# A change to a kernel

A Trainium2 kernel in Tile for eight cores. Each change is traced through the code before it is run; then its result is given, and at the end why.

## The reference

~~~python
import numpy as np
import jax
import jax.numpy as jnp
def _softmax(x, axis=-1):
    return jax.nn.softmax(x, axis=axis)
def _gelu(x):
    return jax.nn.gelu(x, approximate=True)
def _silu(x):
    return jax.nn.silu(x)
def _sigmoid(x):
    return jax.nn.sigmoid(x)
def _layernorm(x, axis=-1, eps=1e-05):
    m = jnp.mean(x, axis=axis, keepdims=True)
    v = jnp.var(x, axis=axis, keepdims=True)
    return (x - m) / jnp.sqrt(v + eps)
def _scatter_add(tgt, idx, src, axis=0):
    return tgt.at[idx].add(src)
def _segment_sum(src, seg, n):
    return jax.ops.segment_sum(src, seg, n)
kernel_name = 'mk_adj_resnorm_d2_adj_r2_957858'
def setup_float32(seed: int=0):
    np.random.seed(seed)
    _w = jnp.asarray
    def _rec_inputs():
        import jax
        import jax.numpy as jnp
        _gk = jax.random.key(0)
        x = -0.000125 + 0.9999 * jax.random.normal(jax.random.fold_in(_gk, 1), (16, 512, 512), jnp.float32)
        _a = jax.random.bernoulli(jax.random.fold_in(_gk, 2), 0.00390625, (16, 512, 512))
        _a = jnp.logical_or(_a, jnp.swapaxes(_a, -1, -2))
        _a = jnp.logical_or(_a, jnp.eye(512, dtype=bool))
        _af = _a.astype(jnp.float32)
        _af = _af * jax.random.uniform(jax.random.fold_in(_gk, 3), (16, 512, 512), jnp.float32, 0.05, 0.999994)
        adj = _af
        return (x, adj)
    x, adj = _rec_inputs()
    def _L0_gnn_setup():
        import jax, jax.numpy as jnp
        import numpy as np
        B, N, H, E = (64, 256, 512, 4)
        BN_EPS = 1e-05
        key = jax.random.key(0)
        ks = jax.random.split(key, 6)
        x = jax.random.normal(ks[0], (B, N, H), dtype=jnp.float32)
        adj = jax.random.uniform(ks[1], (B, N, N), dtype=jnp.float32)
        stdv = 1.0 / np.sqrt(H)
        expert_w = jax.random.uniform(ks[2], (E, H, H), minval=-stdv, maxval=stdv, dtype=jnp.float32)
        r_std = 1.0 / np.sqrt(H)
        router_w = jax.random.uniform(ks[3], (H, E), minval=-r_std, maxval=r_std, dtype=jnp.float32)
        router_b = jax.random.uniform(ks[4], (E,), minval=-r_std, maxval=r_std, dtype=jnp.float32)
        bn_gamma = jnp.ones((E, H), dtype=jnp.float32)
        bn_beta = jnp.zeros((E, H), dtype=jnp.float32)
        return {'x': x, 'adj': adj, 'router_w': router_w, 'router_b': router_b, 'expert_w': expert_w, 'bn_gamma': bn_gamma, 'bn_beta': bn_beta}
    _L0_gnn_all = _L0_gnn_setup()
    _L0_gnn_in = {k: v for k, v in _L0_gnn_all.items() if k in ('router_w', 'router_b', 'expert_w', 'bn_gamma', 'bn_beta')}
    del _L0_gnn_all
    def _L1_gnn_setup():
        import jax, jax.numpy as jnp
        import numpy as np
        NUM_HEADS = 16
        key = jax.random.key(0)
        ks = jax.random.split(key, 7)
        B, N, D = (16, 256, 512)
        return {'x': jax.random.normal(ks[0], (B, N, D), dtype=jnp.float32), 'spatial_encoding': jax.random.normal(ks[1], (B, N, N), dtype=jnp.float32), 'edge_encoding': jax.random.normal(ks[2], (B, N, N), dtype=jnp.float32), 'Wq': jax.random.normal(ks[3], (D, D), dtype=jnp.float32) * D ** (-0.5), 'Wk': jax.random.normal(ks[4], (D, D), dtype=jnp.float32) * D ** (-0.5), 'Wv': jax.random.normal(ks[5], (D, D), dtype=jnp.float32) * D ** (-0.5), 'Wo': jax.random.normal(ks[6], (D, D), dtype=jnp.float32) * D ** (-0.5)}
    _L1_gnn_all = _L1_gnn_setup()
    _L1_gnn_in = {k: v for k, v in _L1_gnn_all.items() if k in ('Wq', 'Wk', 'Wv', 'Wo')}
    del _L1_gnn_all
    return {'x': x, 'adj': adj, 'L0_gnn_router_w': _L0_gnn_in['router_w'], 'L0_gnn_router_b': _L0_gnn_in['router_b'], 'L0_gnn_expert_w': _L0_gnn_in['expert_w'], 'L0_gnn_bn_gamma': _L0_gnn_in['bn_gamma'], 'L0_gnn_bn_beta': _L0_gnn_in['bn_beta'], 'L1_gnn_Wq': _L1_gnn_in['Wq'], 'L1_gnn_Wk': _L1_gnn_in['Wk'], 'L1_gnn_Wv': _L1_gnn_in['Wv'], 'L1_gnn_Wo': _L1_gnn_in['Wo']}
def reference_float32(x, adj, L0_gnn_router_w, L0_gnn_router_b, L0_gnn_expert_w, L0_gnn_bn_gamma, L0_gnn_bn_beta, L1_gnn_Wq, L1_gnn_Wk, L1_gnn_Wv, L1_gnn_Wo):
    import jax
    import jax.numpy as jnp
    def _L0_gnn_ref(x, adj, router_w, router_b, expert_w, bn_gamma, bn_beta):
        import jax, jax.numpy as jnp
        import numpy as np
        B, N, H, E = (64, 256, 512, 4)
        BN_EPS = 1e-05
        scores = x.mean(axis=1) @ router_w + router_b
        top1 = jnp.argmax(scores, axis=-1)
        n_exp = expert_w.shape[0]
        W = expert_w[top1]
        support = jnp.einsum('bnh,bhk->bnk', x, W)
        out = jnp.einsum('bnm,bmk->bnk', adj, support)
        s = jax.ops.segment_sum(out.sum(axis=1), top1, num_segments=n_exp)
        ss = jax.ops.segment_sum((out * out).sum(axis=1), top1, num_segments=n_exp)
        cnt = jax.ops.segment_sum(jnp.ones_like(top1, dtype=out.dtype), top1, num_segments=n_exp) * out.shape[1]
        cnt = jnp.maximum(cnt, 1.0)[:, None]
        mean = s / cnt
        var = ss / cnt - mean * mean
        m = mean[top1][:, None, :]
        inv = jax.lax.rsqrt(var[top1][:, None, :] + BN_EPS)
        y = (out - m) * inv * bn_gamma[top1][:, None, :] + bn_beta[top1][:, None, :]
        return jax.nn.relu(y)
    def _L1_gnn_ref(x, spatial_encoding, edge_encoding, Wq, Wk, Wv, Wo):
        import jax, jax.numpy as jnp
        import numpy as np
        NUM_HEADS = 16
        B, N, D = x.shape
        H = NUM_HEADS
        hd = D // H
        scale = D ** (-0.5)
        def split_heads(t):
            return t.reshape(B, N, H, hd).transpose(0, 2, 1, 3)
        q = split_heads(x @ Wq.T)
        k = split_heads(x @ Wk.T)
        v = split_heads(x @ Wv.T)
        bias = (spatial_encoding + edge_encoding)[:, None]
        a = jnp.einsum('bhnd,bhmd->bhnm', q, k) * scale + bias
        row_nonzero = jnp.any(a != 0, axis=-1, keepdims=True)
        a = jnp.where(row_nonzero, a, -jnp.inf)
        p = jax.nn.softmax(a, axis=-1)
        p = jnp.where(jnp.isnan(p), 0.0, p)
        o = jnp.einsum('bhnm,bhmd->bhnd', p, v)
        o = o.transpose(0, 2, 1, 3).reshape(B, N, D)
        return o @ Wo.T
    x = _layernorm(x + _L0_gnn_ref(x, adj, L0_gnn_router_w, L0_gnn_router_b, L0_gnn_expert_w, L0_gnn_bn_gamma, L0_gnn_bn_beta), axis=-1)
    x = _layernorm(x + _L1_gnn_ref(x, adj, adj, L1_gnn_Wq, L1_gnn_Wk, L1_gnn_Wv, L1_gnn_Wo), axis=-1)
    return x
_drawn_inputs = setup_float32
def setup_float32(seed=0):
    import zlib
    import numpy as np
    out = dict(_drawn_inputs(seed))
    spreads = {'L0_gnn_bn_gamma': (1.0, 0.2), 'L0_gnn_bn_beta': (0.0, 0.1)}
    factors = {'L1_gnn_Wq': 3.478, 'L1_gnn_Wk': 3.484}
    for name, (base, spread) in spreads.items():
        noise = np.random.default_rng([zlib.crc32(name.encode()), seed]).standard_normal(out[name].shape)
        drawn = base * np.exp(spread * noise) if base else spread * noise
        out[name] = jnp.asarray(drawn.astype(out[name].dtype))
    for name, factor in factors.items():
        out[name] = (out[name] * factor).astype(out[name].dtype)
    return out
def setup_inputs():
    return {k: jnp.asarray(v).astype(jnp.bfloat16) for k, v in setup_float32(0).items()}
def reference(**inputs):
    out = reference_float32(**{k: v.astype(jnp.float32) for k, v in inputs.items()})
    return jax.tree.map(lambda v: v.astype(jnp.bfloat16), out)
~~~

## The kernel

This version passes the check below. Parts that the changes do not touch are left out, as marked.

~~~python
import contextlib
from collections import deque
import numpy as np
import concourse.bass as bass
from concourse import mybir
from concourse.kernels.custom_comms.operand import get_peer_info
from concourse.libnrt import ArmIdentity
F32 = mybir.dt.float32
BF16 = mybir.dt.bfloat16
I32 = mybir.dt.int32
AF = mybir.ActivationFunctionType
ALU = mybir.AluOpType
# ... lines 13 to 18 left out
NB = 2
N = 512
D = 512
T = 4
# ... lines 23 to 27 left out
LMID = 20.0
# ... lines 29 to 37 left out
def kernel(tc, ins, outs):
# ... lines 39 to 41 left out
    ident_np = np.eye(128, dtype=np.float32)
    sel_np = np.zeros((128, 16), np.float32)
# ... lines 44 to 47 left out
    sel_np[:, 10:14] = np.arange(4)[None, :]
# ... lines 49 to 54 left out
    with contextlib.ExitStack() as st:
        cp = st.enter_context(tc.sbuf_pool(name="const", bufs=1))
        wp = st.enter_context(tc.sbuf_pool(name="work", bufs=1))
        pp = st.enter_context(tc.sbuf_pool(name="probs", bufs=2))
        sp = st.enter_context(tc.sbuf_pool(name="small", bufs=2))
        ps = st.enter_context(tc.psum_pool(name="ps", bufs=5))
        po = st.enter_context(tc.psum_pool(name="po", bufs=2))
        pf = st.enter_context(tc.psum_pool(name="pf", bufs=1))
        def bank(dt=F32):
            return ps.tile([128, 512 if dt == F32 else 1024], dt, name="s", tag="s")
        def olbank(dt=F32):
            return po.tile([128, 512 if dt == F32 else 1024], dt, name="ol", tag="ol")
        def fbank():
            return pf.tile([128, 512], F32, name="f", tag="f")
        ms = contextlib.ExitStack()
        st.enter_context(ms)
        ms.enter_context(tc.manual_schedule(engines={PE, ACT, DVE, SP}))
        nc.scalar.preload_act_table_set("natural_log_exp_and_others")
        xn = [wp.tile([128, T, D], BF16, name=f"xn{b}", tag=f"A{b}") for b in range(NB)]
        an = [wp.tile([128, T, N], BF16, name=f"an{b}", tag=f"B{b}") for b in range(NB)]
# ... lines 75 to 80 left out
        def load_w(w):
            wraw[w] = wp.tile([128, T, D], BF16, name=f"raw{w}", tag=f"R{w}")
            nc.sync.dma_start(out=wraw[w][:], in_=ins[f"L1_gnn_{w}"][:, :].rearrange("(t p) h -> p t h", p=128))
        nc.scalar.dma_start(out=identf[:], in_=ident_d[:, :])
        for b in range(NB):
            xv = x[b].rearrange("(t p) d -> p t d", p=128)
            av_ = adj[b].rearrange("(t p) m -> p t m", p=128)
            for dst, src in ((an[b], av_), (xn[b], xv)):
                if b == 0:
                    for i in range(2):
                        nc.sync.dma_start(out=dst[:, 2 * i : 2 * i + 2, :], in_=src[:, 2 * i : 2 * i + 2, :])
                else:
                    nc.sync.dma_start(out=dst[:], in_=src)
        for w in ("Wq", "Wk", "Wv"):
# ... lines 95 to 102 left out
        def warm_pe(n):
            w = fbank()
            for _ in range(n):
                nc.tensor.matmul(w[:], lhsT=warm[:, 0:128], rhs=warm[:], start=True, stop=True)
        warm_pe(6)
        ones_f = cp.tile([128, 128], F32, name="ones_f")
        nc.vector.memset(ones_f[:], 1.0)
        ones32 = cp.tile([128, 32], BF16, name="ones32")
        nc.vector.memset(ones32[:], 1.0)
        inv_d = cp.tile([128, 1], BF16, name="inv_d")
        nc.vector.memset(inv_d[:], 1.0 / D)
        eps = cp.tile([128, 1], F32, name="eps")
        nc.vector.memset(eps[:], LN_EPS)
        identb = cp.tile([128, 128], BF16, name="identb")
# ... lines 117 to 129 stand in the diff
        xs = cp.tile([128, NB, T], F32, name="xs")
        sc = cp.tile([1, NB, NE], F32, name="sc")
        oh1 = cp.tile([1, NB, NE], F32, name="oh1")
        oh = cp.tile([128, NB, NE], F32, name="oh")
        idx = cp.tile([1, NB], I32, name="idx")
        iota = self32[:, 10:14]
        def transpose4(src, outs_, t_outer):
            order = [(t, h) for t in range(T) for h in range(T)] if t_outer else [(t, h) for h in range(T) for t in range(T)]
            for t, h in order:
                nc.tensor.transpose(
                    outs_[h][:, t * 128 : (t + 1) * 128], src[:, t, h * 128 : (h + 1) * 128], identb[:]
                )
        def x_transpose(b):
            tps = [bank(BF16), olbank(BF16), olbank(BF16), bank(BF16)]
            transpose4(xn[b], tps, False)
            for h in range(T):
                nc.scalar.activation(xT[b][:, h, :], tps[h][:, 0:512], AF.Copy, accum_out=xs[:, b, h : h + 1])
        def adj_transpose(b):
            tps = [bank(BF16), olbank(BF16), bank(BF16), olbank(BF16)]
            transpose4(an[b], tps, b == 0)
            for m in range(T):
                if m % 2 and b == 0:
                    nc.scalar.activation(aT[b][:, m, :], tps[m][:, 0:512], AF.Copy)
                else:
                    nc.vector.tensor_copy(aT[b][:, m, :], tps[m][:, 0:512])
        def route(b):
            spm = fbank()
# ... lines 157 to 160 left out
            nc.vector.scalar_tensor_tensor(
                sc[:, b, :], spm[0:1, 0:NE], 1.0 / N, rbb[0:1, :], op0=ALU.mult, op1=ALU.add
            )
            mx = sp.tile([1, 1], F32, name="mx")
            nc.vector.tensor_reduce(mx[:], sc[:, b, :], axis=AX.X, op=ALU.max)
            pen = sp.tile([1, NE], F32, name="pen")
            nc.vector.tensor_scalar(pen[:], sc[:, b, :], mx[:], 4.0, op0=ALU.is_lt, op1=ALU.mult)
            nc.vector.tensor_tensor(pen[:], pen[:], iota[0:1, :], op=ALU.add)
            mi = sp.tile([1, 1], F32, name="mi")
# ... lines 170 to 178 left out
        def agg(b, hs=range(T), extra_dve=None):
            for h in hs:
                tps = bank()
# ... lines 182 to 189 left out
        def expert(b, extra_act=None, extra_dve=None):
            for k in range(T):
                ops = bank()
# ... lines 193 to 197 left out
                bs = sp.tile([128, 6], F32, name="bs")
                nc.vector.bn_stats(bs[:], ops[:])
                nc.vector.bn_aggr(ST[:, b, k, :], bs[:])
                nc.scalar.activation(oT[b][:, k, :], ops[:], AF.Copy)
# ... lines 202 to 205 left out
        rsw = {w: cp.tile([128, T], F32, name=f"rs{w}") for w in ("Wq", "Wk", "Wv")}
        def row_mean(w, t):
            junk = sp.tile([128, D], BF16, name="junk")
            nc.scalar.activation(junk[:], wraw[w][:, t, :], AF.Copy, scale=1.0 / D, accum_out=rsw[w][:, t : t + 1])
# ... lines 210 to 212 left out
        lacc = cp.tile([128, 256], F32, name="lacc")
        nc.gpsimd.memset(lacc[:], 0.0)
        aq = [wp.tile([128, 7, 1, N], BF16, name=f"aq{b}", tag=f"G{3 + b}") for b in range(NB)]
        def adj_square(b):
            for m in range(T):
                nc.gpsimd.tensor_tensor(aq[b][:, m, 0, :], aT[b][:, m, :], aT[b][:, m, :], op=ALU.mult)
        def adj_guard():
            f = fbank()
            for b in range(NB):
                for m in range(T):
                    for t in range(T):
                        nc.tensor.matmul(
                            f[:, b * T + t : b * T + t + 1], lhsT=aq[b][:, m, 0, t * 128 : (t + 1) * 128],
                            rhs=ones32[:, 0:1], start=b == 0 and m == 0 and t == 0,
                            stop=b == NB - 1 and m == T - 1 and t == T - 1,
                        )
            arow = cp.tile([128, 2 * T], F32, name="arow")
            nc.vector.tensor_copy(arow[:], f[:, 0 : 2 * T])
            nc.vector.tensor_scalar(goodp[:, 0 : 2 * T], arow[:], ADJ2, None, op0=ALU.is_le)
            nc.vector.scalar_tensor_tensor(
                goodp[:, 0 : 2 * T], arow[:], 0.0, goodp[:, 0 : 2 * T], op0=ALU.is_gt, op1=ALU.mult
            )
        def exp_adj(b):
            for h in range(2):
                nc.scalar.activation(eT[b][:, 2 * h : 2 * h + 2], aT[b][:, 2 * h : 2 * h + 2], AF.Exp, scale=2.0)
# ... lines 238 to 248 left out
        for t in range(T):
            row_mean("Wq", t)
        agg(1, range(0, 2), extra_dve=lambda h: center("Wq", h))
        route(1)
        exp_adj(1)
        agg(1, range(2, 4), extra_dve=lambda h: center("Wq", h))
        for t in range(T):
            row_mean("Wk", t)
        def gsel_compute():
            gps = olbank(BF16)
            nc.tensor.transpose(gps[:, 0:32], gb[:], identb[0:32, 0:32])
            nc.vector.tensor_copy(gbT[:], gps[:, 0:32].rearrange("p (a e t) -> p a e t", a=2, e=NE))
            for b in range(NB):
                gtmp = sp.tile([128, 2, T, NE], F32, name="gtmp")
                nc.vector.tensor_tensor(
                    gtmp[:],
                    gbT[:].rearrange("p a e t -> p a t e"),
                    oh[:, b, :].unsqueeze(1).unsqueeze(1).to_broadcast([128, 2, T, NE]),
                    op=ALU.mult,
                )
                nc.vector.tensor_reduce(gsel[:, :, b, :], gtmp[:], axis=AX.X, op=ALU.add)
        gbT = cp.tile([128, 2, NE, T], F32, name="gbT")
        gsel = cp.tile([128, 2, NB, T], F32, name="gsel")
        ohp = fbank()
# ... lines 273 to 277 left out
        nc.vector.tensor_scalar(ohs[:], oh[0:16, 0, :], self32[0:16, 8:9], None, op0=ALU.mult)
        nc.vector.scalar_tensor_tensor(ohs[:], oh[0:16, 1, :], self32[0:16, 9:10], ohs[:], op0=ALU.mult, op1=ALU.add)
# ... lines 280 to 284 left out
        expert(0, extra_act=lambda k: row_mean("Wv", k), extra_dve=lambda k: center("Wk", k))
        expert(1, extra_dve=lambda k: k < 1 and center("Wv", k))
        wT = {w: wp.tile([128, T, D], BF16, name=f"wT{w}") for w in ("Wq", "Wk", "Wv", "Wo")}
        def transpose_w(w, act=(1, 3), tiles=range(T)):
            for h in tiles:
                tp = bank(BF16)
                for t in range(T):
                    nc.tensor.transpose(tp[:, t * 128 : (t + 1) * 128], wraw[w][:, t, h * 128 : (h + 1) * 128], identb[:])
                if h in act:
                    nc.scalar.activation(wT[w][:, h, :], tp[:, 0:512], AF.Copy)
                else:
                    nc.vector.tensor_copy(wT[w][:, h, :], tp[:, 0:512])
        transpose_w("Wo", act=range(T))
        sq = cp.tile([128, NB, T], F32, name="sq")
        nc.vector.tensor_tensor(sq[:], ST[:, :, :, 0], ST[:, :, :, 0], op=ALU.mult)
        nc.vector.tensor_tensor(ST[:, :, :, 1], ST[:, :, :, 1], sq[:], op=ALU.add)
        sps = fbank()
# ... lines 302 to 308 left out
            cc.wait_inc(recv, inc, acquire=[sta[:]])
        match = cp.tile([128, NB], F32, name="match")
        mtmp = cp.tile([128, NB, NE], F32, name="mtmp")
        nc.vector.tensor_tensor(
            mtmp[:], oh[:], oha[:].unsqueeze(1).to_broadcast([128, NB, NE]), op=ALU.mult
        )
        nc.vector.tensor_reduce(match[:], mtmp[:], axis=AX.X, op=ALU.add)
        transpose_w("Wq")
        cps = olbank()
        nc.tensor.matmul(cps[:, 0:NB], lhsT=ones_f[:], rhs=match[:], start=True, stop=True)
# ... lines 319 to 325 stand in the diff
        nc.vector.reciprocal(rcnt[:], cnt[:])
        nc.vector.tensor_tensor(match[:], match[:], rcnt[:], op=ALU.mult)
        selm = cp.tile([128, NB, 8], F32, name="selm")
        nc.vector.tensor_tensor(
# ... lines 330 to 338 stand in the diff
        mean = cp.tile([128, NB, T], F32, name="mean")
        nc.vector.tensor_copy(mean[:], mv[:, :, :, 0])
        nc.vector.tensor_tensor(m2[:], mv[:, :, :, 0], mean[:], op=ALU.mult)
        nc.vector.tensor_tensor(m2[:], mv[:, :, :, 1], m2[:], op=ALU.subtract)
        av = cp.tile([128, NB, T], F32, name="av")
        bv = cp.tile([128, NB, T], F32, name="bv")
        rsqrt_eps(av[:], m2[:])
# ... lines 346 to 352 stand in the diff
        oTn = [wp.tile([128, T, N], BF16, name=f"oTn{b}", tag=["RWq", "RWk"][b]) for b in range(NB)]
        zT = [wp.tile([128, T, N], BF16, name=f"zT{b}", tag=f"F{b}") for b in range(NB)]
        zs = [wp.tile([128, T, N], BF16, name=f"zs{b}", tag=f"C{b}") for b in range(NB)]
        qT = [wp.tile([128, T, N], BF16, name=f"qT{b}", tag=f"A{b}") for b in range(NB)]
        kT = [wp.tile([128, T, N], BF16, name=f"kT{b}", tag=f"B{b}") for b in range(NB)]
        V = [wp.tile([128, T, D], BF16, name=f"V{b}", tag=f"D{b}") for b in range(NB)]
        rstd = [cp.tile([128, T], F32, name=f"rstd{b}") for b in range(NB)]
        zq = {}
        ys = {}
# ... lines 362 to 381 stand in the diff
            mz = f[:, 0 : 2 * T].rearrange("p (t i) -> p t i", i=2)
            mc = mzs[b] = cp.tile([128, T], F32, name=f"mz{b}")
            nc.vector.tensor_copy(mc[:], mz[:, :, 0])
# ... lines 385 to 392 stand in the diff
                    f[:, t * 128 : (t + 1) * 128], rstd[b][:, t : t + 1].to_broadcast([128, 128]), identf[:]
                )
        def bcast_post(b, f):
            nc.vector.tensor_copy(rbc[b], f[:])
        def zscale(b):
            for k in range(T):
                nc.gpsimd.tensor_tensor(zs[b][:, k, :], zT[b][:, k, :], rbc[b], op=ALU.mult)
        def qk_mm(b, d, w, f):
            for h in range(T):
                nc.tensor.matmul(
                    f[:], lhsT=wT[w][:, h, d * 128 : (d + 1) * 128], rhs=zT[b][:, h, :], start=h == 0, stop=h == T - 1
                )
        def qk_post(b, d, w, f, rb=None, n=slice(0, N)):
            dst = qT if w == "Wq" else kT
            nc.vector.tensor_tensor(dst[b][:, d, n], f[:, n], (rbc[b] if rb is None else rb)[:, n], op=ALU.mult)
        def v_mm(b, t, f):
            for h in range(T):
                nc.tensor.matmul(
                    f[:], lhsT=zT[b][:, h, t * 128 : (t + 1) * 128], rhs=wT["Wv"][:, h, :], start=h == 0, stop=h == T - 1
                )
        def v_post(b, t, f):
            nc.vector.tensor_scalar(V[b][:, t, :], f[:], rstd[b][:, t : t + 1], None, op0=ALU.mult)
        def wo_mm(b, t, f, ds=range(T), first=True, last=True):
            for d in ds:
                nc.tensor.matmul(
                    f[:], lhsT=oTn[b][:, d, t * 128 : (t + 1) * 128], rhs=wT["Wo"][:, d, :],
                    start=first and d == ds[0], stop=False if not last else d == ds[-1],
# ... lines 420 to 426 left out
        lnv = {}
        def ln_copy(b, t, f):
            z2 = lnv[b, t] = sp.tile([128, D], F32, name="z2"), sp.tile([128, 3], F32, name="mvt")
            nc.vector.tensor_copy(z2[0][:], f[:])
        def ln_stats(b, t, src=None):
            z2, mvt = lnv[b, t]
            bs = sp.tile([128, 6], F32, name="lbs")
            nc.vector.bn_stats(bs[:], z2[:])
            nc.vector.bn_aggr(mvt[:, 0:2], bs[:])
        def ln_act(b, t):
            mvt = lnv[b, t][1]
            rsqrt_eps(mvt[:, 2:3], mvt[:, 1:2])
        def ln_out(b, t):
            z2, mvt = lnv.pop((b, t))
            nc.vector.tensor_scalar(
                ob[b][:, t, :], z2[:], mvt[:, 0:1], mvt[:, 2:3], op0=ALU.subtract, op1=ALU.mult
            )
        outv = out[:, :, :].rearrange("(r b) (t p) c -> b p r t c", b=NB, p=128)
        def send(i, cc, recv=None):
# ... lines 446 to 456 left out
                    cc.wait_entry_barrier(synchronizes=[g[:]])
                    cc.wait_inc(recv, total, acquire=[g[:]])
                else:
                    info = get_peer_info(arm.pa, root)
                    cc.remote_dma(
                        g[:, r - 1].rearrange("p t c -> p (t c)"),
                        ob[b][:, t0 : t0 + nt, :].rearrange("p t c -> p (t c)"),
                        remote_sem=recv, pid=info.peer_pid, routing_id=info.peer_routing_id,
                        dma_engine_mask=info.peer_dma_mask,
                    )
# ... lines 467 to 506 stand in the diff
                for m0 in range(0, T, 512 // nw):
                    groups.append((b, n0, nw, q, range(m0, m0 + 512 // nw)))
        p2s, ols = {}, {}
        def scores(g):
            b, n0, nw, q, ms = groups[g]
            tiles = [bank() for _ in range(4)]
            for i, m in enumerate(ms):
                for j in range(4):
                    nc.tensor.matmul(
                        tiles[j][:, i * nw : (i + 1) * nw],
                        lhsT=kT[b][32 * j : 32 * j + 32, q, m * 128 : (m + 1) * 128],
                        rhs=qT[b][32 * j : 32 * j + 32, q, n0 : n0 + nw],
# ... lines 519 to 521 left out
        def probs(g, tiles):
            b, n0, nw, q, ms = groups[g]
            nm = len(ms)
            p = pp.tile([128, 4, nm, nw], BF16, name="p", bufs=2)
            p2 = pp.tile([128, 4, nm, nw], BF16, name="p2", bufs=3)
            for j in range(4):
                nc.scalar.activation(
                    p[:, j], tiles[j][:].rearrange("p (a n) -> p a n", a=nm), AF.Exp, scale=float(D) ** -0.5
                )
                if j % 2:
                    for i in range(0, nm, 2):
                        nc.vector.tensor_tensor(
                            p2[:, j - 1 : j + 1, i : i + 2], p[:, j - 1 : j + 1, i : i + 2],
                            eT[b][:, ms[0] + i : ms[0] + i + 2, n0 : n0 + nw].unsqueeze(1).to_broadcast([128, 2, 2, nw]),
                            op=ALU.mult,
# ... lines 537 to 542 stand in the diff
            if ms[0] == 0:
                ols[b, n0, q] = olbank()
            ol = ols[b, n0, q]
            p2 = p2s.pop(g)
            for i, m in enumerate(ms):
                for j in range(4):
                    h = 4 * q + j
                    nc.tensor.matmul(
                        ol[32 * j : 32 * j + 32, 0:nw], lhsT=V[b][:, m, h * 32 : h * 32 + 32], rhs=p2[:, j, i, :],
                        start=m == 0, stop=False,
                    )
                for j in range(4):
                    nc.tensor.matmul(
# ... lines 556 to 580 stand in the diff
        def flag_send(cc):
            lmx = sp.tile([128, 2], F32, name="lmx")
            nc.vector.tensor_reduce(lmx[:, 0:1], lacc[:], axis=AX.X, op=ALU.max)
            nc.vector.tensor_tensor(late, late, late, op=ALU.mult)
            nc.vector.tensor_reduce(lmx[:, 1:2], late, axis=AX.X, op=ALU.max)
            nc.vector.tensor_scalar(goodp[:, NG - 2 : NG - 1], lmx[:, 0:1], LDEV**4, None, op0=ALU.is_le)
            nc.vector.tensor_scalar(goodp[:, NG - 1 : NG], lmx[:, 1:2], LDEV**2, None, op0=ALU.is_le)
            f = fbank()
            nc.tensor.matmul(f[0:1, 0 : NG], lhsT=ones_f[:, 0:1], rhs=goodp[:], start=True, stop=True)
            nc.vector.tensor_copy(flag[:], f[0:1, 0 : NG])
# ... lines 591 to 593 left out
        def flag_recv(cc, inc):
            cc.wait_inc(cc.sems[len(G)], inc, acquire=[flags[:]])
            total = sp.tile([1, 1], F32, name="total")
            nc.vector.tensor_reduce(total[:], flags[:].rearrange("p r f -> p (r f)"), axis=AX.X, op=ALU.add)
            nc.vector.tensor_scalar(nbad[:], total[:], -1.0, 8.0 * 128 * (NG), op0=ALU.mult, op1=ALU.add)
        def slow_path():
            scale = float(D) ** -0.5
            for b in range(NB):
                ad = wp.tile([128, T, N], BF16, name=f"ad{b}", tag=f"eT{b}")
                nc.sync.dma_start(out=ad[:], in_=adj[b].rearrange("(t p) m -> p t m", p=128))
                for t in range(T):
                    rows = slice(t * 128, (t + 1) * 128)
                    for q in range(T):
                        ol = olbank()
                        for j in range(4):
                            h = 4 * q + j
                            sps_ = bank()
# ... lines 611 to 614 left out
                            a = sp.tile([128, N], F32, name="slow_a", tag="z2")
                            nc.vector.scalar_tensor_tensor(
                                a[:], sps_[:], 0.5 * scale, ad[:, t, :], op0=ALU.mult, op1=ALU.add
                            )
                            mm = sp.tile([128, 4], F32, name="slow_m")
                            nc.vector.tensor_reduce(mm[:, 0:1], a[:], axis=AX.X, op=ALU.max)
                            nc.vector.tensor_reduce(mm[:, 1:2], a[:], axis=AX.X, op=ALU.min)
                            nc.vector.tensor_scalar(mm[:, 2:3], mm[:, 0:1], 0.0, None, op0=ALU.is_gt)
                            nc.vector.scalar_tensor_tensor(
                                mm[:, 2:3], mm[:, 1:2], 0.0, mm[:, 2:3], op0=ALU.is_lt, op1=ALU.max
                            )
                            nc.vector.tensor_scalar(mm[:, 1:2], mm[:, 0:1], -2.0, None, op0=ALU.mult)
                            nc.scalar.activation(a[:], a[:], AF.Exp, scale=2.0, bias=mm[:, 1:2], accum_out=mm[:, 3:4])
                            nc.vector.reciprocal(mm[:, 3:4], mm[:, 3:4])
                            nc.vector.tensor_tensor(mm[:, 3:4], mm[:, 3:4], mm[:, 2:3], op=ALU.mult)
                            pn = sp.tile([128, N], BF16, name="slow_p", tag="y", bufs=4)
                            nc.vector.tensor_scalar(pn[:], a[:], mm[:, 3:4], None, op0=ALU.mult)
                            pt = bank(BF16)
# ... lines 633 to 636 left out
                            pT = sp.tile([128, N], BF16, name="slow_pT", tag="junk")
                            nc.scalar.activation(pT[:], pt[:, 0:512], AF.Copy)
                            for m in range(T):
                                nc.tensor.matmul(
                                    ol[32 * j : 32 * j + 32, 0:128], lhsT=V[b][:, m, h * 32 : h * 32 + 32],
                                    rhs=pT[:, m * 128 : (m + 1) * 128], start=m == 0, stop=m == T - 1,
                                )
                        nc.vector.tensor_copy(oTn[b][:, q, rows], ol[:, 0:128])
                for t in range(T):
                    f = fbank()
                    res_mm(b, t, f)
                    wo_mm(b, t, f, first=False)
                    ln_copy(b, t, f)
                    ln_stats(b, t)
                    ln_act(b, t)
                    ln_out(b, t)
            for first, count in ((0, 2), (2, 3)):
                with tc.collective(
                    replica_groups=GROUPS, shared_outs=[g[:] for g in G[first : first + count]], sems=count,
                    alternate_barrier_sems=True,
                ) as cc:
                    for i in range(count):
# ... lines 659 to 728 stand in the diff
                    G.append(wp.tile([128, 7, nt, D], BF16, name=f"G{i}"))
                cc = col.enter_context(
                    tc.collective(
                        replica_groups=GROUPS, shared_outs=[*(g_[:] for g_ in G), flags[:]], sems=len(G) + 1,
                        alternate_barrier_sems=True,
# ... lines 734 to 764 stand in the diff
        ln_act(1, 3)
        ln_out(1, 3)
        flag_inc = flag_send(cc)
        send(4, cc)
        flag_recv(cc, flag_inc)
        col.close()
        ms.close()
        bad = nc.values_load(nbad[:], min_val=0, max_val=8 * 128 * (NG))
        with tc.If(bad > 0):
            slow_path()
~~~

## The check

Each version is built for the chip and then run in the instruction-level simulator with its race detector on. The run must end, and the outputs must be finite and agree with the reference within bounds. A version can fail by a data race, a semaphore race, a deadlock, NaN or inf, wrong values, a read of memory that it has not written, or a refusal by the build. The simulator fills memory that was never written with NaN and refuses most reads of bytes that still belong to an earlier tile. Tile gives a tile its slot at its first write; tiles of one tag take their slots in the order in which the code first writes them, while other ready work may be reordered; a deadlock over slots is found when the kernel is built.

## Change 1, to the kernel above

~~~diff
--- before.py
+++ after.py
@@ -117,13 +117,17 @@
         nc.vector.tensor_copy(identb[:], identf[:])
         rwf = cp.tile([128, T, NE], F32, name="rwf")
         nc.vector.tensor_copy(rwf[:], rwb[:])
+        def rsqrt_ln(dst, src):
+            nc.scalar.activation(dst, src, AF.Ln, bias=eps[:])
+        def rsqrt_exp(dst):
+            nc.scalar.activation(dst, dst, AF.Exp, scale=-0.5)
         def rsqrt_eps(dst, src):
-            nc.scalar.activation(dst, src, AF.Ln, bias=eps[:])
-            nc.scalar.activation(dst, dst, AF.Exp, scale=-0.5)
+            rsqrt_ln(dst, src)
+            rsqrt_exp(dst)
         xT = [wp.tile([128, T, N], BF16, name=f"xT{b}", tag=f"X{b}") for b in range(NB)]
         aT = [wp.tile([128, T, N], BF16, name=f"aT{b}", tag=f"D{b}") for b in range(NB)]
         eT = [wp.tile([128, T, N], BF16, name=f"eT{b}") for b in range(NB)]
-        oT = [wp.tile([128, T, N], F32, name=f"oT{b}", tag=f"Z{b}") for b in range(NB)]
+        oT = [wp.tile([128, T, N], BF16, name=f"oT{b}", tag=f"Z{b}") for b in range(NB)]
         tT = [wp.tile([128, T, N], BF16, name=f"tT{b}", tag=f"F{b}") for b in range(NB)]
         wsel = [wp.tile([128, T, D], BF16, name=f"wsel{b}", tag=f"C{b}") for b in range(NB)]
         ST = cp.tile([128, NB, T, 2], F32, name="ST")
@@ -319,7 +323,6 @@
         for t in range(1, T):
             center("Wv", t)
         transpose_w("Wk")
-        gsel_compute()
         cnt = cp.tile([128, NB], F32, name="cnt")
         rcnt = cp.tile([128, NB], F32, name="rcnt")
         nc.vector.tensor_scalar(cnt[:], cps[:, 0:NB], 0.125, 1.0 / N, op0=ALU.mult, op1=ALU.max)
@@ -330,9 +333,9 @@
             selm[:], match[:].unsqueeze(2).to_broadcast([128, NB, 8]),
             self32[:, 0:8].unsqueeze(1).to_broadcast([128, NB, 8]), op=ALU.mult,
         )
+        gsel_compute()
         transpose_w("Wv")
-        adj_guard()
-        pst = fbank()
+        pst = olbank()
         nc.tensor.matmul(pst[:, 0:16], lhsT=sta[:], rhs=selm[:].rearrange("p b c -> p (b c)"), start=True, stop=True)
         mv = pst[:, 0:16].rearrange("p (b t s) -> p b t s", b=NB, s=2)
         m2 = cp.tile([128, NB, T], F32, name="m2")
@@ -346,7 +349,8 @@
         nc.vector.tensor_tensor(av[:], av[:], gsel[:, 0], op=ALU.mult)
         nc.vector.tensor_tensor(bv[:], mean[:], av[:], op=ALU.mult)
         nc.vector.tensor_tensor(bv[:], gsel[:, 1], bv[:], op=ALU.subtract)
-        warm_pe(7)
+        adj_guard()
+        warm_pe(8)
         chunks = [(0, 0, 2), (0, 2, 2), (1, 0, 2), (1, 2, 1), (1, 3, 1)]
         G = []
         ob = [wp.tile([128, T, D], BF16, name=f"ob{b}", tag=["RWv", "RWo"][b]) for b in range(NB)]
@@ -362,20 +366,25 @@
         def y_tile(b, k):
             y = ys[b, k] = sp.tile([128, N], BF16, name="y", bufs=4)
             nc.scalar.activation(y[:], oT[b][:, k, :], AF.Relu, scale=av[:, b, k : k + 1], bias=bv[:, b, k : k + 1])
-        def z_tile(b, k, eng):
-            if k == 0 and b == 0:
-                sq_ = wp.tile([128, 7, 2, N], BF16, name="zq", tag="G2")
-                zq[0], zq[1] = sq_[:, 0:T, 0], sq_[:, 0:T, 1]
-            nc.vector.tensor_tensor(zT[b][:, k, :], ys.pop((b, k))[:], xT[b][:, k, :], op=ALU.add)
-            eng.tensor_tensor(zq[b][:, k, :], zT[b][:, k, :], zT[b][:, k, :], op=ALU.mult)
-        def stats_mm(b, f, ks=range(T)):
+        zqt = wp.tile([128, 7, 2, N], BF16, name="zq", tag="G2")
+        zq[0], zq[1] = zqt[:, 0:T, 0], zqt[:, 0:T, 1]
+        def y_tile2(b, k, eng):
+            y = ys[b, k] = sp.tile([128, N], BF16, name="y", bufs=4)
+            eng.tensor_scalar(
+                y[:], oT[b][:, k, :], av[:, b, k : k + 1], bv[:, b, k : k + 1], op0=ALU.mult, op1=ALU.add
+            )
+            eng.tensor_scalar_max(y[:], y[:], 0.0)
+        def z_tile(b, k, eng, eng2=None):
+            eng.tensor_tensor(zT[b][:, k, :], ys.pop((b, k))[:], xT[b][:, k, :], op=ALU.add)
+            (eng2 or eng).tensor_tensor(zq[b][:, k, :], zT[b][:, k, :], zT[b][:, k, :], op=ALU.mult)
+        def stats_mm(b, f, ks=range(T), first=True, last=True):
             for k in ks:
                 for t in range(T):
                     for i, src in enumerate((zT[b], zq[b])):
                         nc.tensor.matmul(
                             f[:, 2 * t + i : 2 * t + i + 1], lhsT=src[:, k, t * 128 : (t + 1) * 128],
-                            rhs=inv_d[:], start=k == 0 and t == 0 and i == 0,
-                            stop=k == T - 1 and t == T - 1 and i == 1,
+                            rhs=inv_d[:], start=first and k == ks[0] and t == 0 and i == 0,
+                            stop=last and k == ks[-1] and t == T - 1 and i == 1,
                         )
         mzs, vzs = {}, {}
         def stats_dve(b, f):
@@ -385,8 +394,8 @@
             vz = vzs[b] = cp.tile([128, T], F32, name=f"vz{b}")
             nc.vector.tensor_tensor(vz[:], mz[:, :, 0], mc[:], op=ALU.mult)
             nc.vector.tensor_tensor(vz[:], mz[:, :, 1], vz[:], op=ALU.subtract)
-        def stats_act(b):
-            rsqrt_eps(rstd[b][:], vzs[b][:])
+        rbc = [wp.tile([128, N], F32, name=f"rbc{b}")[:] for b in range(NB)]
+        late = cp.tile([128, 256], F32, name="late")[:]
         def bcast_mm(b, f):
             for t in range(T):
                 nc.tensor.transpose(
@@ -467,40 +476,42 @@
             nc.sync.dma_start(out=outv[b, :, 0, t0 : t0 + nt], in_=ob[b][:, t0 : t0 + nt, :], cond=pid == 0)
             for t in range(nt):
                 nc.sync.dma_start(out=outv[b, :, 1:8, t0 + t], in_=g[:, :, t], cond=pid == 0)
-        units = deque()
-        early, dve_jobs, act_jobs = {}, {}, {}
-        def unit(mm, dve):
-            units.append((mm, dve))
+        plan, early, dve_jobs, act_jobs = {}, {}, {}, {}
         def run_pe(g):
-            if not units:
+            if g not in plan:
                 warm_pe(2)
-            else:
-                mm, dve = units.popleft()
-                f = fbank()
+            for mm, post, mk in plan.pop(g, []):
+                f = mk()
                 mm(f)
-                early.setdefault(g, []).append(lambda: dve(f, g))
+                early.setdefault(g, []).append(lambda post=post, f=f: post(f, g))
         def run(jobs, g):
             for fn in jobs.pop(g, []):
                 fn()
-        def qk_unit(b, d, w):
-            unit(lambda f: qk_mm(b, d, w, f), lambda f, g: qk_post(b, d, w, f))
-        def v_unit(b, t):
-            unit(lambda f: v_mm(b, t, f), lambda f, g: v_post(b, t, f))
-        def wo_unit(b, t):
+        def unit(g, mm, post, mk=fbank):
+            plan.setdefault(g, []).append((mm, post, mk))
+        def qk_unit(g, b, d, w, mk=fbank):
+            unit(g, lambda f: qk_mm(b, d, w, f), lambda f, g: qk_post(b, d, w, f), mk)
+        def v_unit(g, b, t, mk=fbank):
+            unit(g, lambda f: v_mm(b, t, f), lambda f, g: v_post(b, t, f), mk)
+        def act_rsqrt(g, dst, src):
+            act_jobs.setdefault((g, 1), []).append(lambda: rsqrt_ln(dst, src))
+            act_jobs.setdefault((g, 2), []).append(lambda: rsqrt_exp(dst))
+        def wo_unit(g, b, t):
             def mm(f):
                 res_mm(b, t, f)
                 wo_mm(b, t, f, first=False)
             def post(f, g):
                 ln_copy(b, t, f)
                 dve_jobs.setdefault(g, []).append(lambda: ln_stats(b, t))
-                act_jobs.setdefault(g + 1, []).append(lambda: ln_act(b, t))
+                mvt = lnv[b, t][1]
+                act_rsqrt(g + 1, mvt[:, 2:3], mvt[:, 1:2])
                 def finish():
                     ln_out(b, t)
                     for i, (cb, t0, nt) in enumerate(chunks):
                         if (cb, t0 + nt - 1) == (b, t):
                             send(i, opened[0])
                 dve_jobs.setdefault(g + 1, []).append(finish)
-            unit(mm, post)
+            unit(g, mm, post)
         groups = []
         for b, n0, nw in ((0, 0, 256), (0, 256, 256), (1, 0, 256), (1, 256, 128), (1, 384, 128)):
             for q in range(T):
@@ -537,6 +548,7 @@
                         )
                 if j == 1:
                     run(early, g)
+                run(act_jobs, (g, j))
             p2s[g] = p2
         def pv(g):
             b, n0, nw, q, ms = groups[g]
@@ -556,25 +568,33 @@
                         ol[32 * j : 32 * j + 32, nw : 2 * nw], lhsT=ones32[:], rhs=p2[:, j, i, :],
                         start=False, stop=m == T - 1,
                     )
-        def normalize(g):
+        def ends_block(g):
+            return 0 <= g and groups[g][4][-1] == T - 1
+        lns = {}
+        def norm_ln(g):
             b, n0, nw, q, ms = groups[g]
-            if ms[-1] == T - 1:
-                ol = ols.pop((b, n0, q))
-                ln = sp.tile([128, nw], F32, name="ln", bufs=4)[:]
-                if g >= len(groups) - 2:
-                    ln = late[:, (g % 2) * 128 : (g % 2 + 1) * 128]
-                lr = sp.tile([128, nw], F32, name="lr")
-                nc.scalar.activation(ln, ol[:, nw : 2 * nw], AF.Ln, scale=float(np.exp(-LMID)))
-                nc.scalar.activation(lr[:], ln, AF.Exp, scale=-1.0)
-                nc.vector.scalar_tensor_tensor(
-                    oTn[b][:, q, n0 : n0 + nw], ol[:, 0:nw], float(np.exp(-LMID)), lr[:], op0=ALU.mult, op1=ALU.mult
-                )
-                if g >= len(groups) - 2:
-                    return
-                l4 = sp.tile([128, nw], F32, name="l4", bufs=2)
-                nc.gpsimd.tensor_tensor(l4[:], ln, ln, op=ALU.mult)
-                nc.gpsimd.tensor_tensor(l4[:], l4[:], l4[:], op=ALU.mult)
-                nc.gpsimd.tensor_tensor(lacc[:, 0:nw], lacc[:, 0:nw], l4[:], op=ALU.add)
+            ol = ols[b, n0, q]
+            ln = sp.tile([128, nw], F32, name="ln", bufs=4)[:]
+            if g >= len(groups) - 2:
+                ln = late[:, (g % 2) * 128 : (g % 2 + 1) * 128]
+            lns[g] = ln, sp.tile([128, nw], F32, name="lr")
+            nc.scalar.activation(ln, ol[:, nw : 2 * nw], AF.Ln, scale=float(np.exp(-LMID)))
+        def norm_exp(g):
+            ln, lr = lns[g]
+            nc.scalar.activation(lr[:], ln, AF.Exp, scale=-1.0)
+        def norm_mul(g):
+            b, n0, nw, q, ms = groups[g]
+            ol = ols.pop((b, n0, q))
+            ln, lr = lns.pop(g)
+            nc.vector.scalar_tensor_tensor(
+                oTn[b][:, q, n0 : n0 + nw], ol[:, 0:nw], float(np.exp(-LMID)), lr[:], op0=ALU.mult, op1=ALU.mult
+            )
+            if g >= len(groups) - 2:
+                return
+            l4 = sp.tile([128, nw], F32, name="l4", bufs=2)
+            nc.gpsimd.tensor_tensor(l4[:], ln, ln, op=ALU.mult)
+            nc.gpsimd.tensor_tensor(l4[:], l4[:], l4[:], op=ALU.mult)
+            nc.gpsimd.tensor_tensor(lacc[:, 0:nw], lacc[:, 0:nw], l4[:], op=ALU.add)
         flag = cp.tile([1, NG], F32, name="flag")
         flags = cp.tile([1, 8, NG], F32, name="flags")
         nbad = cp.tile([1, 1], I32, name="nbad")
@@ -659,70 +679,80 @@
                         send(first + i, cc, cc.sems[i])
         col = contextlib.ExitStack()
         opened = []
-        for k in range(T):
+        for k in range(3):
             y_tile(0, k)
-        zz = wp.tile([128, T, N], F32, name="zz", tag="Z0")
-        rbc, late = [zz[:, 0], zz[:, 1]], zz[:, 2, 0:256]
-        y_tile(1, 0)
-        y_tile(1, 1)
+        y_tile2(0, 3, nc.vector)
         fk, fq, f = olbank(), olbank(), fbank()
-        for k in range(T):
-            z_tile(0, k, nc.vector)
+        order = (3, 0, 1, 2)
+        for k in order:
+            z_tile(0, k, nc.vector, nc.gpsimd if k == 3 else nc.vector)
+        def kq0_mm(k):
             for w, dst in (("Wk", fk), ("Wq", fq)):
-                nc.tensor.matmul(dst[:], lhsT=wT[w][:, k, 0:128], rhs=zT[0][:, k, :], start=k == 0, stop=k == T - 1)
-            stats_mm(0, f, [k])
+                nc.tensor.matmul(dst[:], lhsT=wT[w][:, k, 0:128], rhs=zT[0][:, k, :], start=k == 3, stop=k == 2)
+        kq0_mm(3)
+        kq0_mm(0)
+        stats_mm(0, f, [0], last=False)
+        kq0_mm(1)
+        stats_mm(0, f, [1, 3], first=False, last=False)
+        stats_mm(0, f, [2], first=False)
+        kq0_mm(2)
         stats_dve(0, f)
-        stats_act(0)
+        rsqrt_eps(rstd[0][:], vzs[0][:])
         fv0 = bank()
         v_mm(0, 0, fv0)
         fb = bank()
         bcast_mm(0, fb)
+        nc.scalar.activation(V[0][:, 0, :], fv0[:], AF.Copy, scale=rstd[0][:, 0:1])
         nc.scalar.activation(rbc[0], fb[:], AF.Copy)
-        fk1 = bank()
-        qk_mm(0, 1, "Wk", fk1)
-        qk_post(0, 0, "Wk", fk)
-        qk_post(0, 0, "Wq", fq, n=slice(0, 256))
-        nc.scalar.activation(V[0][:, 0, :], fv0[:], AF.Copy, scale=rstd[0][:, 0:1])
+        lo, hi = slice(0, 256), slice(256, 512)
+        qk_post(0, 0, "Wk", fk, n=lo, rb=rbc[0])
+        qk_post(0, 0, "Wq", fq, n=lo, rb=rbc[0])
         s0 = scores(0)
-        qk_post(0, 0, "Wq", fq, n=slice(256, 512))
-        qk_post(0, 1, "Wk", fk1)
-        late_v = {}
-        for t, mk in ((1, fbank), (2, olbank), (3, olbank)):
-            late_v[t] = mk()
-            v_mm(0, t, late_v[t])
-            if t == 1:
-                v_post(0, t, late_v[t])
-            else:
-                early.setdefault(t - 2, []).append(lambda t=t: v_post(0, t, late_v[t]))
-        qk_unit(0, 1, "Wq")
-        for d in (2, 3):
-            qk_unit(0, d, "Wk")
-            qk_unit(0, d, "Wq")
+        qk_post(0, 0, "Wk", fk, n=hi)
+        qk_post(0, 0, "Wq", fq, n=hi)
+        for k in (0, 1):
+            y_tile(1, k)
+            z_tile(1, k, nc.gpsimd)
+        for k in (2, 3):
+            y_tile2(1, k, nc.gpsimd)
+            z_tile(1, k, nc.gpsimd)
+        zscale(0)
         def stats_post(f, g):
             stats_dve(1, f)
-            act_jobs.setdefault(g, []).append(lambda: stats_act(1))
-        unit(lambda f: stats_mm(1, f), stats_post)
-        unit(lambda f: bcast_mm(1, f), lambda f, g: bcast_post(1, f))
-        for t in range(T - 1):
-            v_unit(1, t)
-        wo_unit(0, 0)
-        wo_unit(0, 1)
-        for d in (0, 1):
-            qk_unit(1, d, "Wk")
-            qk_unit(1, d, "Wq")
-        v_unit(1, 3)
-        for d in (2, 3):
-            qk_unit(1, d, "Wk")
-            qk_unit(1, d, "Wq")
-        wo_unit(0, 2)
-        wo_unit(0, 3)
+            act_jobs.setdefault((g + 1, 0), []).append(lambda: rsqrt_ln(rstd[1][:], vzs[1][:]))
+            act_jobs.setdefault((g + 1, 1), []).append(lambda: rsqrt_exp(rstd[1][:]))
+        qk_unit(0, 0, 1, "Wk")
+        v_unit(0, 0, 1, olbank)
+        qk_unit(1, 0, 1, "Wq")
+        v_unit(1, 0, 2, olbank)
+        qk_unit(2, 0, 2, "Wk")
+        v_unit(2, 0, 3, olbank)
+        qk_unit(3, 0, 2, "Wq")
+        qk_unit(4, 0, 3, "Wk")
+        qk_unit(5, 0, 3, "Wq")
+        unit(6, lambda f: stats_mm(1, f), stats_post)
+        v_unit(7, 1, 0)
+        unit(8, lambda f: bcast_mm(1, f), lambda f, g: bcast_post(1, f))
+        dve_jobs[9] = [lambda: zscale(1)]
+        v_unit(9, 1, 1)
+        wo_unit(10, 0, 0)
+        wo_unit(11, 0, 1)
+        qk_unit(12, 1, 0, "Wk")
+        qk_unit(13, 1, 0, "Wq")
+        qk_unit(14, 1, 1, "Wk")
+        qk_unit(15, 1, 1, "Wq")
+        v_unit(16, 1, 2)
+        v_unit(17, 1, 3)
+        qk_unit(18, 1, 2, "Wk")
+        qk_unit(19, 1, 2, "Wq")
+        qk_unit(20, 1, 3, "Wk")
+        qk_unit(21, 1, 3, "Wq")
+        wo_unit(22, 0, 2)
+        wo_unit(24, 0, 3)
+        wo_unit(26, 1, 0)
+        wo_unit(27, 1, 1)
+        wo_unit(30, 1, 2)
         last = len(groups) - 1
-        dve_jobs[0] = [lambda: z_tile(1, 0, nc.gpsimd), lambda: y_tile(1, 2)]
-        dve_jobs[1] = [lambda: z_tile(1, 1, nc.gpsimd), lambda: y_tile(1, 3)]
-        dve_jobs[2] = [lambda: z_tile(1, 2, nc.gpsimd)]
-        dve_jobs[3] = [lambda: z_tile(1, 3, nc.gpsimd)]
-        dve_jobs.setdefault(4, []).append(lambda: zscale(0))
-        dve_jobs.setdefault(15, []).append(lambda: zscale(1))
         for g in range(last + 1):
             if g == 10:
                 for i, (_, _, nt) in enumerate(chunks):
@@ -734,31 +764,31 @@
                     )
                 )
                 opened.append(cc)
-            if g == 26:
-                wo_unit(1, 0)
-                wo_unit(1, 1)
-            if g == 30:
-                wo_unit(1, 2)
             tiles = scores(g) if g else s0
             if g >= 2:
                 pv(g - 2)
             run_pe(g)
+            done = ends_block(g - 2)
+            if done:
+                act_jobs.setdefault((g, 1), []).append(lambda: norm_ln(g - 2))
+                act_jobs.setdefault((g, 2), []).append(lambda: norm_exp(g - 2))
             probs(g, tiles)
-            run(act_jobs, g)
+            if done:
+                norm_mul(g - 2)
             run(dve_jobs, g)
-            if g >= 2:
-                normalize(g - 2)
+        assert not plan and not early and not act_jobs and not dve_jobs
         pv(last - 1)
-        normalize(last - 1)
-        run(act_jobs, last + 1)
-        run(dve_jobs, last + 1)
-        assert not units and not early and not act_jobs and not dve_jobs
+        norm_ln(last - 1)
+        norm_exp(last - 1)
+        norm_mul(last - 1)
         tail = bank()
         res_mm(1, 3, tail)
         wo_mm(1, 3, tail, ds=range(0, 2), first=False, last=False)
         pv(last)
+        norm_ln(last)
         wo_mm(1, 3, tail, ds=range(2, 3), first=False, last=False)
-        normalize(last)
+        norm_exp(last)
+        norm_mul(last)
         wo_mm(1, 3, tail, ds=range(3, 4), first=False)
         lnv[1, 3] = tail, sp.tile([128, 3], F32, name="mvt")
         ln_stats(1, 3)
~~~

### Trace

1. The hunks, in order.
 - `rsqrt_eps` is split into `rsqrt_ln` and `rsqrt_exp`; `oT` (tags Z0, Z1) goes from F32 to BF16.
 - `gsel_compute` moves after `selm`; `pst` goes from `fbank` to `olbank`; `adj_guard` moves after `bv`, with `warm_pe(8)`.
 - `zqt` (tag G2) is created up front; `y_tile2` is new; `z_tile` takes two engines; `stats_mm` takes `first`/`last`.
 - `rbc` and `late` become tiles of their own; `stats_act` goes.
 - Units become a `plan` keyed by group; `act_jobs` is keyed by `(g, j)` and run inside `probs`.
 - `normalize` splits into `norm_ln`, `norm_exp` and `norm_mul`.
 - The prologue, the schedule and the tail are rewritten.

2. Space. `oT` falls from 8 KiB to 4 KiB per batch, so tags Z0 and Z1 lose 8 KiB together, since `zz` also lived in Z0. `rbc` adds 2 × 2 KiB and `late` adds 1 KiB. The pool shrinks by 3 KiB.

3. `po` has two slots; does the moved `pst` block them? The order of first writes is `cps` (slot 0), `gps` (slot 1), `pst` (slot 0), `fk` (slot 1), `fq` (slot 0). `cps` is read by the `cnt` line, which DVE meets before the `pst` matmul needs `selm`. `gps` is read by the copy to `gbT`, and `pst` by the lines for `mean`, `m2` and their neighbours. Every reader stands before the next user of the slot, and `gsel` is written before `av[:] * gsel[:, 0]`. No cycle forms.

4. `adj_guard` on the single `pf` slot: its `f` is read by `arow`, then `warm_pe(8)` takes the slot, then the statistics bank `f`. `aq` (G3, G4) has its last read here, long before G is opened at g = 10. `zq` in G2 has its last read at unit 6, also before g = 10.

5. Start and stop flags. `kq0_mm` runs k = 3, 0, 1, 2 with `start=k == 3` and `stop=k == 2`, which is the first and last trip. `stats_mm(0, f, [0], last=False)` starts once at k = 0, t = 0, i = 0; then `[1, 3]` and `[2]` follow with `first=False`, and the last one stops. One start per bank leaves the other seven columns with clear bits, which overwrite first and then add, as the Trainium skill says of matmuls without `first_mm` on PSUM. The column sums hold.

6. Operands of `y_tile2`: BF16 in and out in SBUF, two F32 `[128, 1]` scalars of the same dtype, and no PSUM for GpSimd. `y` has four slots: batch 0 fills them, and y(1,0) takes the slot that z_tile(0,3) has released on DVE. Each reader is ahead in the code.

7. Prologue, g = 0. `groups[0]` is b = 0, n0 = 0, nw = 256, m in {0, 1}, so `scores(0)` reads kT columns 0:256 and qT columns 0:256, exactly the two `lo` posts. The `hi` posts stand before `scores(1)`, which reads kT columns 256:512. `ps` holds five banks: `fv0`, `fb` and four score tiles make six, and the last waits for `fv0`, which ACT reads ahead of the softmax.

8. Is each q/k row ready? For b = 0, q = 1 is read at g = 2 (units 0, 1), q = 2 at g = 4 (units 2, 3), q = 3 at g = 6 (units 4, 5). For b = 1, q = 0 to 3 are read at g = 16, 18, 20, 22, and their units sit at 12/13, 14/15, 18/19, 20/21. V[0] tiles 1, 2, 3 are posted at g = 0, 1, 2; `pv(0)` runs at g = 2 and `pv(1)` at g = 3. V[1] tiles come from units 7, 9, 16, 17, ahead of `pv(16)` at g = 18 and `pv(17)` at g = 19. As to being written, all close.

9. V[1] also needs `rstd[1]`. Who writes it before unit 7's post? `unit(6, ..., stats_post)` posts in `probs(6)` at j = 1. It calls `stats_dve(1, f)`, which fills `vzs[1]`, and files `rsqrt_ln(rstd[1][:], vzs[1][:])` under (7, 0) and `rsqrt_exp(rstd[1][:])` under (7, 1).

10. Now g = 7. `run_pe(7)` issues `v_mm(1, 0, f)` and appends its post to `early[7]`. In `probs(7)` the trips run as follows.
 - j = 0: the softmax Exp, then `run(act_jobs, (7, 0))`, so `rstd[1]` := ln(var + eps).
 - j = 1: the Exp and the DVE multiply, then `if j == 1: run(early, g)`, so `v_post(1, 0, f)` emits `V[1][:, 0, :] = f * rstd[1][:, 0:1]`.
 - Still j = 1, on the next line: `run(act_jobs, (7, 1))`, so `rstd[1]` := exp(-0.5 · rstd[1]).

 The post is traced between the logarithm and the exponential.

11. Could Tile's dependencies repair the order? They follow the code: `v_post` is a read after the Ln write, and the Exp is a later write that must wait for that read. The semaphores therefore preserve the wrong order. Nothing rewrites `V[1][:, 0, :]` afterwards. No race arises, because the semaphores order the three accesses, and no unwritten read, because the bytes hold a finite logarithm.

12. Size of the error. z is x plus a relu of a normalised value, so its variance is a little above 1, perhaps 1.3. The logarithm is then about 0.3, where the reciprocal root is about 0.87. The first 128 keys of batch 1 carry values about a third of their proper size. Every row of batch 1 gives weight to these keys, and the scaled Wq and Wk make some rows rest heavily on them. The closing layer norm does not undo a change of direction, so the miss is well beyond bf16 rounding. The guard flags test adjacency rows and softmax sums, not V, so `slow_path` is not called; it would read the same V anyway.

13. Other users of `rstd[1]`: `bcast_mm(1, f)` is unit 8, after (7, 1), so `rbc[1]` and hence qT, kT and zs of batch 1 are right. V[1] tiles 1 to 3 post at g ≥ 9. For batch 0, `rsqrt_eps` is complete before `fv0` is scaled. Only tile 0 of V[1] is hit.

14. The rest. `act_rsqrt(g + 1, ...)` files slots 1 and 2, and `finish` runs in `dve_jobs` after `probs`, so `ln_out` sees the full result. `norm_ln` at (g, 1) and `norm_exp` at (g, 2) precede `norm_mul`. wo units 10, 11, 22, 24, 26, 27, 30 follow the norms of groups 7 (g = 9), 15 (g = 17), 23 (g = 25) and 27 (g = 29). Jobs filed for 31 run at g = 31, so the assert is met. `late` is filled by groups 30 and 31 before `flag_send`.

15. Weighing. Slots, banks, flags and operands close on the printed lines. One fault is certain on every schedule: `v_post(1, 0)` is traced before `rsqrt_exp(rstd[1])`, so a quarter of batch 1's values is scaled by a logarithm. The forecast is finite but wrong outputs.

Verdict before the run: it gives wrong values (chance of passing: 4 in 100).

### Result

The version gave wrong values.

~~~text
AssertionError: relative error 9.163883e-02 > 2e-2
assert 0.0916388324036368 < 0.02
~~~

## Trying a fix

Step 10 found it: `v_post(1, 0, f)` reads `rstd[1]` while it holds the logarithm. The relative error 9.163883e-02, against the bound 2e-2, fits one wrongly scaled tile of `V[1]`. The exponential needs the (7, 0) slot, before `early[7]` runs; other `rsqrt` pairs precede their readers.

~~~diff
--- before.py
+++ after.py
@@ -721,5 +721,5 @@
             stats_dve(1, f)
             act_jobs.setdefault((g + 1, 0), []).append(lambda: rsqrt_ln(rstd[1][:], vzs[1][:]))
-            act_jobs.setdefault((g + 1, 1), []).append(lambda: rsqrt_exp(rstd[1][:]))
+            act_jobs.setdefault((g + 1, 0), []).append(lambda: rsqrt_exp(rstd[1][:]))
         qk_unit(0, 0, 1, "Wk")
         v_unit(0, 0, 1, olbank)
~~~

Both halves now sit in the (7, 0) list, logarithm first, so `rstd[1]` is finished before the post at j = 1. ACT waits only for `vzs[1]`, which DVE writes in group 6, so no cycle arises. No tile or bank is added, and the closing assert still finds every job consumed. The remaining risk is a second numerical fault hidden under the first, such as the BF16 rounding of `oT`; one coarser rounding should stay inside 2e-2. Chance of passing: 90 in 100.

The patched version passed the check.

The pass confirms that `rstd[1]` has to be finished before the post at j = 1; the patched version was not run on a chip. The patch cures the fault. It gives up one part of the change for batch 1: the two halves no longer sit in separate trips of the softmax. The printed lines show no other pair to mend, and the feared BF16 rounding of `oT` stayed within the bound.

## Why change 1 failed

The rule comes from the code and Tile's tracking: a read traced before a write gets the old value, and Tile's semaphores keep that order. The first kernel was protected because `stats_act(1)` issued Ln and Exp together, after `probs`, and batch 1's V units came in later groups. A chip would be harmed too (not run): the wrong order is in the program itself.

The trace in hindsight. Step 10 decided it by running g = 7 trip by trip, and step 9 supplied the two keys (7, 0) and (7, 1). Step 2's "The pool" is loose, since `rbc` lies in `wp` and `late` in `cp`: `wp` shrinks by 4 KiB and `cp` grows by 1 KiB, and only their sum falls by 3 KiB. The group numbers recount: 8 groups for each 256-wide block and 4 for each 128-wide one give 32, with batch 1 starting at 16.

The size in step 12 is an estimate on an assumed variance of 1.3; the result confirms only that the miss exceeds the bound, at about 4.6 times it. The pass of the patched version, whose only difference is the key of one job, settles the simulator's side of the slot, flag and unit-order checks in steps 3 to 8 and 14. The trace named no second fault, and the run showed none.

To carry over. When a change splits an in-place two-part computation into jobs at separate trips, run the trips from the first part to the second and check that no consumer of the finished value is traced before the second part, whether it is queued for the same trip or for an earlier one.
